# A change to a kernel

A Trainium2 kernel in raw Bass. Each change is traced through the code before it is run; then its result is given, and at the end why.

## The inputs

From the reference program:

~~~python
kernel_name = 'mk_decoder_preln_d1_seqx_r4_ad7e61'
~~~

The reference program's inputs, by name, type and shape:

~~~text
x: float32 [8, 256, 512]
ctx_2048: float32 [8, 256, 512]
L0_attn_Wq: float32 [512, 512]
L0_attn_bq: float32 [512]
L0_attn_Wk: float32 [512, 512]
L0_attn_bk: float32 [512]
L0_attn_Wv: float32 [512, 512]
L0_attn_bv: float32 [512]
L0_attn_Wo: float32 [512, 512]
L0_attn_bo: float32 [512]
L0_xattn_ssm_kernel: float32 [32, 512]
L0_xattn_D: float32 [32]
L0_ffn_Wr: float32 [512, 12]
L0_ffn_br: float32 [12]
L0_ffn_w1: float32 [12, 512, 1280]
L0_ffn_b1: float32 [12, 1280]
L0_ffn_w2: float32 [12, 1280, 512]
L0_ffn_b2: float32 [12, 512]
L0_ffn_Wp1: float32 [512, 256]
L0_ffn_bp1: float32 [256]
L0_ffn_Wp2: float32 [256, 1]
L0_ffn_bp2: float32 [1]
~~~

## The kernel

This version passes the check below. Parts that the changes do not touch are left out, as marked.

~~~python
from contextlib import ExitStack
import concourse.bass as bass
from concourse import mybir
F32 = mybir.dt.float32
F32R = mybir.dt.float32r
I32 = mybir.dt.int32
BF16 = mybir.dt.bfloat16
U32 = mybir.dt.uint32
ACT = mybir.ActivationFunctionType
ALU = mybir.AluOpType
AX_X = mybir.AxisListType.X
P = 128
B, S, D = 8, 256, 512
KD = D // P
TPB = S // P
NT = B * TPB
HEADS = 16
HD = D // HEADS
START, RECENT = 26, 64
NK = START + RECENT
SCALE = float(HD) ** -0.5
EPS = 1e-5
# ... lines 23 to 34 left out
GROUP = 4
# ... lines 36 to 44 left out
WS = KD * FF + KF * D
WC = 512
# ... lines 47 to 60 left out
HALVES = 2
BH = B // HALVES
C_GRP = C_TRASH + 1
NCONST = C_GRP + 2 * BH - 1
def view(ap, off, dims):
    return bass.AP(tensor=ap.tensor, offset=ap.offset + off, ap=[ap.ap[0]] + [list(d) for d in dims])
def bc(ap, n):
    return bass.AP(tensor=ap.tensor, offset=ap.offset, ap=[list(d) for d in ap.ap] + [[0, n]])
class Steps:
    def __init__(self, eng, sem, base=0):
        self.eng, self.sem, self.base, self.n = eng, sem, base, 0
    def do(self, ins):
        self.n += 1
        ins.then_inc(self.sem, 1)
        self.eng.wait_ge(self.sem, self.base + self.n)
def attention(nc, xs, cst, x, wqT, wkT, wvT, woT, bq, bk, bv, bo, consts, qe, taps, diag, kpad):
    with ExitStack() as ctx:
        def sb(name, shape, dt=F32):
            return ctx.enter_context(nc.sbuf_tensor(name, shape, dt))
        def psum(name, shape):
            return ctx.enter_context(nc.psum_tensor(name, shape, F32))
        def sem(name):
            return ctx.enter_context(nc.semaphore(name))
        whi = [sb(n, [P, KD * D], F32R) for n in ("wq_hi", "wk_hi", "wv_hi", "wo_hi")]
        wlo = [sb(n, [P, KD * D], F32R) for n in ("wq_lo", "wk_lo", "wv_lo", "wo_lo")]
# ... lines 86 to 94 stand in the diff
        qkb = sb("qkb", [P, 3, D])
        rc = sb("rc", [P, D])
        rs = sb("rs", [P, D])
        qT = sb("qT", [P, TPB, KD, P])
        kT = sb("kT", [P, KD, NK])
        vv = sb("vv", [NK, D])
        mx = sb("mx", [P, HEADS])
        nmx = sb("nmx", [P, TPB, HEADS])
        pm = sb("pm", [P, TPB, HEADS * NK])
        den = sb("den", [P, TPB, HEADS])
        rden = sb("rden", [P, TPB, HEADS])
        pT = sb("pT", [NK, HEADS * P])
        oh, ol = (sb(n, [P, KD, P], F32R) for n in ("oT_hi", "oT_lo"))
        yo = sb("yo", [P, D])
# ... lines 109 to 115 stand in the diff
        kp = pT[0:SH, 0:KPAD]
        bank = psum("bank", [P, 8, 512])
        ps_t = bank[:, 0]
# ... lines 119 to 125 stand in the diff
        std_ready = sem("std_ready")
        xn_ready = sem("xn_ready")
        w_rounded, w_split = sem("w_rounded_a"), sem("w_split")
        xh_ready, oh_ready = sem("xh_ready_a"), sem("oh_ready")
        xt_done = sem("xt_done")
        qkt_done = sem("qkt_done")
# ... lines 132 to 134 left out
        p_evac = sem("p_evac")
# ... lines 136 to 145 left out
        dve_step = sem("dve_step")
        pool_step = sem("pool_step")
        stats_done = sem("stats_done")
        aggr_done = sem("aggr_done")
# ... lines 150 to 152 left out
        rstd1_ready = sem("rstd1_ready")
        xn1_ready = sem("xn1_ready")
# ... lines 155 to 177 stand in the diff
        @block.sync
        def _(sp):
            xt = x.rearrange("b (t p) d -> p (b t) d", p=P)
            def load_x(i):
                part = slice(TPB * X_PARTS[i][0], TPB * X_PARTS[i][1])
                sp.dma_start(xs[:, part, :], xt[:, part, :]).then_inc(x_in[i], 16)
            def load_w(j, src, done):
                sp.dma_start(raw[j].rearrange("p (k n) -> p k n", k=KD),
                             src.rearrange("(k p) n -> p k n", p=P)).then_inc(done, 16)
            load_x(0)
            load_w(WQ_, wqT, wq_in)
# ... lines 189 to 197 stand in the diff
            sp.wait_ge(pad_ready, 1)
            sp.dma_start(kpad, kp).then_inc(pad_out, 16)
            sp.wait_ge(pad_out, 16)
        @block.scalar
# ... lines 202 to 208 stand in the diff
            def evac(done, n, dst, src):
                act.wait_ge(done, n)
                nc.scalar.activation(dst, src, ACT.Copy).then_inc(t_evac, 1)
            def round_w(j):
                act.wait_ge((wq_in, wk_in, wv_in, wo_in)[j], 16)
                for f in range(2):
                    part = slice(f * KD * D // 2, (f + 1) * KD * D // 2)
                    nc.scalar.activation(whi[j][:, part], raw[j][:, part], ACT.Copy)\
                        .then_inc(w_rounded, 1)
# ... lines 218 to 224 stand in the diff
                evac(qkt_done, 3 * b + t + 1, qT[:, t].rearrange("p k n -> p (k n)"), ps_t[:])
            def evac_k(b):
                evac(qkt_done, 3 * b + 3, kT[:], ps_t[:].rearrange("p (k n) -> p k n", k=KD)[:, :, 0:NK])
            def exps(b, t, halves=(0, 1), at=4):
                for f in halves:
                    act.wait_ge(nmx_ready, 4 * b + 2 * t + f + 1)
                    for s in range(8 * f, 8 * f + 8):
                        last = nc.scalar.activation(pm[:, t, s * NK:(s + 1) * NK],
                                                    bank[:, at + s // 4, (s % 4) * NK:(s % 4 + 1) * NK], ACT.Exp,
                                                    bias=nmx[:, t, s:s + 1], scale=SCALE,
                                                    accum_out=den[:, t, s:s + 1])
                    last.then_inc(exp_done, 1)
            def evac_pt(b, t):
                for f in range(2):
                    act.wait_ge(pt_done, 4 * b + 2 * t + f + 1)
                    nc.scalar.activation(view(pT[:], f * 8 * P, [[4 * P, 2], [1, 4 * P]]),
                                         ps_s[0:NK, 2 * f:2 * f + 2], ACT.Copy).then_inc(pt_evac, 1)
            def evac_n(b):
                act.wait_ge(nt_done, 2 * b + 1)
                nc.scalar.activation(q_tile(qe, b, 0), ps_tile(ps_t), ACT.Copy).then_inc(t_evac, 1)
# ... lines 245 to 266 stand in the diff
            round_w(WQ_)
# ... lines 268 to 284 stand in the diff
            evac_pt(b, 0)
            exps(b, 1, (1,), 0)
            evac_o(b, 0)
            evac_n(b - 1)
            evac_o(b, 1)
            evac_n(b)
        @block.gpsimd
        def _(pool):
            def rope(b, j, steps):
                idx = p_qkv(b, j)
                pool.wait_ge(p_evac, idx + 1)
                n = P if j < 2 else NK
                src = qkb[0:n, j]
# ... lines 298 to 306 left out
                steps.do(nc.gpsimd.tensor_tensor(full(rc[0:n]), full(src), cos, ALU.mult))
                nc.gpsimd.tensor_tensor(pair(out, 0), pair(rc[0:n], 0), pair(rs[0:n], 0), ALU.subtract)
                nc.gpsimd.tensor_tensor(pair(out, 1), pair(rc[0:n], 1), pair(rs[0:n], 1), ALU.add)\
                    .then_inc(roped, 1)
                pool.wait_ge(roped, roped_index(b, j) + 1)
            def roped_index(b, j):
# ... lines 313 to 375 stand in the diff
                    dve.wait_ge(w_rounded, 2 * j + f + 1)
                    nc.vector.tensor_tensor(wlo[j][:, part], raw[j][:, part], whi[j][:, part].bitcast(F32),
                                            ALU.subtract).then_inc(w_split, 1)
# ... lines 379 to 385 stand in the diff
            def low_o(b, t):
                dve.wait_ge(oh_ready, 2 * b + t + 1)
                nc.vector.tensor_tensor(ol[:], ps_o[:], oh[:].bitcast(F32), ALU.subtract).then_inc(o_evac, 1)
            def rope_first(j):
                dve.wait_ge(p_evac, j + 1)
                n = P if j < 2 else NK
                src, half_ = qkb[0:n, j], HD // 2
# ... lines 393 to 398 left out
                nc.vector.tensor_tensor(pair(rs[0:n], 0), pair(src, 1), sin, ALU.mult)
                nc.vector.tensor_tensor(pair(rs[0:n], 1), pair(src, 0), sin, ALU.mult)
                steps.do(nc.vector.tensor_tensor(full(rc[0:n]), full(src), cos, ALU.mult))
# ... lines 402 to 410 stand in the diff
                                            ALU.mult).then_inc(nmx_ready, 1)
            def softmax_sum(b, t, steps, halves=(0, 1)):
                for f in halves:
                    dve.wait_ge(exp_done, 4 * b + 2 * t + f + 1)
                    probs = view(half(pm, t, f), 0, [[NK, 8], [1, NK]])
# ... lines 416 to 428 stand in the diff
            def variance(b):
                dve.wait_ge(stats1_done, TPB * b + TPB)
                settle()
                for t in range(TPB):
                    nc.vector.bn_aggr(mv1[:, t], stats1[:, t]).then_inc(aggr1_done, 1)
                dve.wait_ge(aggr1_done, TPB * b + TPB)
                nc.vector.tensor_scalar(rstd1[:], mv1[:, :, 1], EPS, None, ALU.add).then_inc(var1_ready, 1)
            def normalise_1(b):
                dve.wait_ge(rstd1_ready, b + 1)
                if not isinstance(b, int) or b:
                    dve.wait_ge(nt_done, TPB * b)
                for t in range(TPB):
                    nc.vector.tensor_scalar(xn1[:, t], xs[:, TPB * b + t], mv1[:, t, 0:1], rstd1[:, t:t + 1],
                                            ALU.subtract, ALU.mult).then_inc(xn1_ready, 1)
# ... lines 443 to 521 stand in the diff
                if f == 0:
                    dve.wait_ge(pv_done, 2 * B - 1)
# ... lines 524 to 543 stand in the diff
        @block.tensor
        def _(pe):
            pe.wait_ge(c_in, 16)
            ident = cst[:, C_ID:C_ID + P]
# ... lines 548 to 571 stand in the diff
                        pe.wait_ge(w_split, 2 * j + k // 2 + 1)
                    part = slice(k * D, (k + 1) * D)
                    nc.tensor.matmul(out, hi[k], whi[j][:, part], start=(k == 0), stop=False)
                    nc.tensor.matmul(out, hi[k], wlo[j][:, part], start=False, stop=False)
                lo_wait()
# ... lines 577 to 596 stand in the diff
                    pe.wait_ge(t_evac, t_qk(b, 2) + 1)
                if free is None:
# ... lines 599 to 607 left out
            def p_t(b, t, f):
                pe.wait_ge(p_ready, 4 * b + 2 * t + f + 1)
                for h in range(8 * f, 8 * f + 8):
                    last = nc.tensor.transpose(ps_s[0:NK, h // 4, (h % 4) * P:(h % 4 + 1) * P],
                                               pm[:, t, h * NK:(h + 1) * NK], ident)
                last.then_inc(pt_done, 1)
            def p_v(b, t, last=False):
                if last and t:
                    pe.wait_ge(pt_evac_last, 2)
# ... lines 617 to 623 stand in the diff
                        head, at = 4 * k + g, (4 * g + k) * P
# ... lines 625 to 682 stand in the diff
            pe.wait_ge(exp_done, 4 * b + 3)
            p_v(b, 0)
            pe.wait_ge(pt_evac, 4 * b + 2)
# ... lines 686 to 697 stand in the diff
    with ExitStack() as ctx:
        def sb(name, shape, dt=F32):
            return ctx.enter_context(nc.sbuf_tensor(name, shape, dt))
        def sem(name):
            return ctx.enter_context(nc.semaphore(name))
# ... lines 703 to 709 left out
        stats = sb("stats_c", [P, NT, 6])
        mv = sb("mv_c", [P, NT, 2])
        rstd = sb("rstd_c", [P, NT])
        nmr = sb("nmr_c", [P, NT])
        power = sb("power_c", [P, 1])
        wr_sb = sb("wr_sb", [P, KD, HD])
        br_sb = sb("br_sb", [P, E])
        xn = sb("xn_c", [P, 2, D])
# ... lines 718 to 721 left out
        ps = ctx.enter_context(nc.psum_tensor("ps_b", [P, 8, 512], F32))
# ... lines 723 to 734 left out
        stats_done, aggr = sem("stats_done_c"), sem("aggr_c")
# ... lines 736 to 738 left out
        xt_done = sem("xt_done_c")
# ... lines 740 to 762 left out
        def _(sp):
# ... lines 764 to 774 left out
            def store(n):
                rows = slice(token_tile(n) * P, (token_tile(n) + 1) * P)
                sp.wait_ge(x2_ready, n + 1)
                sp.dma_start(x2d[rows], xs[:, token_tile(n)]).then_inc(x2_out, 16)
                sp.wait_ge(xn_ready, n + 1)
                sp.dma_start(xnd[rows], xn[:, n % 2]).then_inc(xn_out[n % 2], 16)
# ... lines 781 to 787 left out
            sp.dma_start(br_sb[:], br.partition_broadcast(P)).then_inc(small_in, 16)
# ... lines 789 to 804 left out
        def _(pool):
# ... lines 806 to 821 left out
            def inverse_std(n):
                pool.wait_ge(aggr, n + 1)
                r = rstd[:, n:n + 1]
                nc.gpsimd.tensor_scalar(r, mv[:, n, 1:2], EPS, None, ALU.add).then_inc(scaled, 1)
                pool.wait_ge(scaled, 2 * n + 1)
                nc.gpsimd.tensor_tensor(r, r, power[:], ALU.pow).then_inc(rstd_ready, 1)
                pool.wait_ge(rstd_ready, n + 1)
                m = nmr[:, n:n + 1]
                nc.gpsimd.tensor_tensor(m, mv[:, n, 0:1], r, ALU.mult).then_inc(scaled, 1)
# ... lines 831 to 848 left out
        def _(act):
# ... lines 850 to 868 left out
            def normalise(n):
                act.wait_ge(nmr_ready, n + 1)
                if n > 1:
                    act.wait_ge(xt_done, n - 1)
                    act.wait_ge(xn_out[n % 2], 16 * (n // 2))
                nc.scalar.activation(xn[:, n % 2], xs[:, token_tile(n)], ACT.Identity, bias=nmr[:, n:n + 1],
                                     scale=rstd[:, n:n + 1]).then_inc(xn_ready, 1)
            def evac_x(n):
                act.wait_ge(xt_done, n + 1)
                if n >= B:
                    act.wait_ge(lt_done, n // GROUP - 1)
                if n < IN_TURNED:
                    ins = nc.scalar.activation(split_row(xT[:, n % B]), gap_view(1), ACT.Copy)
                else:
                    ins = nc.scalar.activation(xT[:, n % B], ps[:, 2 + n % 2], ACT.Copy)
                ins.then_inc(xt_evac, 1)
                return ins
# ... lines 886 to 927 left out
        def _(pe):
# ... lines 929 to 950 left out
            def sum_t(n):
# ... lines 952 to 956 left out
                for l in range(LB):
                    at = (l * B + b) * S + t * P
                    last = nc.tensor.transpose(sums_slot(n, l), res[:, at:at + P], ident)
                last.then_inc(rt_done, 1)
            def x_t(n):
                pe.wait_ge(xn_ready, n + 1)
                free_banks(HALF + 7 + 2 * n if n < IN_TURNED else SH)
                if n > IN_TURNED + 1:
                    pe.wait_ge(xt_evac, n - 1)
                for k in range(KD):
                    last = nc.tensor.transpose(turned_slot(n, k), xn[:, n % 2, k * P:(k + 1) * P], ident)
                last.then_inc(xt_done, 1)
# ... lines 969 to 1016 left out
        def _(dve):
            v = nc.vector
            def contract(h):
# ... lines 1020 to 1034 left out
                v.tensor_reduce(view(res[:], h * CH, [[S, LB * B], [1, CH]]),
                                view(o, 0, [lb_o, [CH, CH], [1, CH]]), AX_X, ALU.add).then_inc(res_ready, 1)
# ... lines 1037 to 1049 left out
            def take_logits(g):
                dve.wait_ge(logit_done, g + 1)
                first = token_tile(GROUP * g)
# ... lines 1053 to 1075 left out
def route(nc, cst, prob, w_hi, w_lo, split_done, wcat, b2, b2_sb, b2_in, b2_ready, xnd, first, tabs):
    gidx, sidx, wt, eid, tstart_i, wexp = tabs
    gi, xg, gi_ready, g_in = first
    with ExitStack() as ctx:
        def sb(name, shape, dt=F32):
            return ctx.enter_context(nc.sbuf_tensor(name, shape, dt))
        def psum(name, shape):
            return ctx.enter_context(nc.psum_tensor(name, shape, F32))
        def sem(name):
            return ctx.enter_context(nc.semaphore(name))
# ... lines 1086 to 1102 left out
        PLACE, TILE = NT * P, NT * COLS
# ... lines 1104 to 1110 left out
        dve_step = sem("dve_step_r")
# ... lines 1112 to 1120 left out
        def value_hot(k):
            at = 2 * PLACE + (k % 2) * 2 * TILE
# ... lines 1123 to 1183 left out
        def _(dve):
            v = nc.vector
            steps = Steps(dve, dve_step)
# ... lines 1187 to 1294 left out
def experts(nc, cst, w_hi, w_lo, stage, stage_in, split_done, wcat, b2, b2_sb, b2_in, b2_ready, b1_sb, xnd, x2d, x2,
# ... lines 1296 to 1299 left out
    with ExitStack() as ctx:
        def sb(name, shape, dt=F32):
            return ctx.enter_context(nc.sbuf_tensor(name, shape, dt))
        def psum(name, shape):
            return ctx.enter_context(nc.psum_tensor(name, shape, F32))
        def sem(name):
            return ctx.enter_context(nc.semaphore(name))
# ... lines 1307 to 1319 left out
        ps_t = psum("ps_td", [P, 3, 512])
# ... lines 1321 to 1342 left out
        def _(sp):
            def load(e, slot):
                n = first_tile(sp, e - 1, 1)
                row = sp.snap(e * D) if not isinstance(e, int) else e * D
                for c in range(NCHUNK):
                    at = sp.snap(e * (P * WS) + c * WC)
# ... lines 1349 to 1362 left out
            for h in range(HALVES):
                part = slice(h * NT // HALVES, (h + 1) * NT // HALVES)
# ... lines 1365 to 1372 left out
        def _(dve):
            def split(e, c):
                n = e * NCHUNK + c
                at = (e % 2) * WS + c * WC
                hi, lo = (view(w[:], at, [[1, WC]]) for w in (w_hi, w_lo))
# ... lines 1378 to 1405 left out
        def _(pool):
# ... lines 1407 to 1409 left out
            def settle(k):
                nc.gpsimd.tensor_tensor(tick[:, k:k + 1], wt[:, 0:1], wt[:, 0:1], ALU.add)
# ... lines 1412 to 1467 left out
        def _(act):
# ... lines 1469 to 1471 left out
            def evac_x(i):
                act.wait_ge(x_done, i + 1)
                act.wait_ge(xl_ready, i + 1)
                nc.scalar.activation(xf[:], ps_x[:], ACT.Copy)
                nc.scalar.activation(xh[:], ps_x[:], ACT.Copy).then_inc(xh_ready, 1)
# ... lines 1477 to 1515 left out
        def _(pe):
# ... lines 1517 to 1521 left out
            def x_t(i, j, par):
                pe.wait_ge(g_in[par], 16 * j + 16)
                pe.wait_ge(xh_ready, i + 1)
                for k in range(KD):
                    last = nc.tensor.transpose(ps_x[:, k * P:(k + 1) * P], xg[:, par, k * P:(k + 1) * P], ident)
                last.then_inc(x_done, 1)
            def part(w, e, at, n):
# ... lines 1529 to 1581 left out
def finish(nc, cst, x2, x2_in, end, gate, out):
# ... lines 1583 to 1585 left out
    with ExitStack() as ctx:
        def sb(name, shape, dt=F32):
            return ctx.enter_context(nc.sbuf_tensor(name, shape, dt))
        def psum(name):
            return ctx.enter_context(nc.psum_tensor(name, [P, HALVES, 512], F32))
        def sem(name):
            return ctx.enter_context(nc.semaphore(name))
# ... lines 1593 to 1608 left out
        def _(sp):
            dst = out.rearrange("b (t p) d -> p (b t) d", p=P)
# ... lines 1611 to 1693 left out
        def sb(stack, name, shape, dt=F32):
            return stack.enter_context(nc.sbuf_tensor(name, shape, dt))
# ... lines 1696 to 1706 left out
                xs = sb(early, "xs", [P, NT, D])
# ... lines 1708 to 1792 left out
~~~

## The check

Each version is built for the chip and then run in the instruction-level simulator with its race detector on. The run must end, and the outputs must be finite and agree with the reference within bounds. A version can fail by a data race, a semaphore race, a deadlock, NaN or inf, wrong values, a read of memory that it has not written, or a refusal by the build. The simulator fills memory that was never written with NaN and refuses most reads of bytes that still belong to an earlier tile.

## Change 1, to the kernel above

~~~diff
--- before.py
+++ after.py
@@ -86,9 +86,9 @@
         raw = [qe[:, j * KD * D:(j + 1) * KD * D] for j in range(4)]
         WQ_, WK_, WV_, WO_ = range(4)
         bias_q, bias_k, bias_v, bias_o = (sb(n, [P, D]) for n in ("bias_q", "bias_k", "bias_v", "bias_o"))
-        stats = sb("stats", [P, NT, 6])
-        mv = sb("mv", [P, NT, 2])
-        rstd = sb("rstd", [P, NT])
+        stats = sb("stats", [P, TPB, 6])
+        mv = sb("mv", [P, TPB, 2])
+        rstd = sb("rstd", [P, TPB])
         xn = sb("xn", [P, TPB, D])
         xh, xl = (sb(n, [P, TPB, KD, P], F32R) for n in ("xT_hi", "xT_lo"))
         xkh, xkl = (sb(n, [P, KD, NK], F32R) for n in ("xkT_hi", "xkT_lo"))
@@ -109,7 +109,7 @@
         stats1 = sb("stats1", [P, TPB, 6])
         mv1 = sb("mv1", [P, TPB, 2])
         rstd1 = sb("rstd1", [P, TPB])
-        power = sb("power", [P, NT])
+        power = sb("power", [P, TPB])
         turn = sb("turn_a", [P, 1])
         xn1 = sb("xn1", [P, TPB, D])
         dd = sb("dd", [SH, 1])
@@ -119,7 +119,8 @@
         ps_o = bank[:, 1].rearrange("p (k n) -> p k n", k=KD)
         ps_p = bank[:, 2:4]
         ps_s = bank[:, 4:8]
-        X_PARTS = ((0, 1), (1, 2), (2, 4), (4, B))
+        X_PARTS = ((0, 1), (1, 2), (2, 3), (3, B))
+        X_LAST = len(X_PARTS) - 1
         x_in = [sem(f"x_in{i}") for i in range(len(X_PARTS))]
         c_in, wq_in, wk_in, wv_in, wo_in, b_in = (sem(n) for n in ("c_in", "wq_in", "wk_in", "wv_in", "wo_in", "b_in"))
         var_ready = sem("var_ready")
@@ -155,23 +156,45 @@
         nt_done = sem("nt_done")
         power_ready = sem("power_ready")
         taps_in, pad_zero, pad_ready, pad_out = (sem(n) for n in ("taps_in", "pad_zero", "pad_ready", "pad_out"))
+        def static(b, n):
+            return isinstance(b, int) and b < n
         def t_xt(b, t):
-            return (t, 5 + t)[b] if isinstance(b, int) and b < 2 else 7 * b - 4 + t
+            if static(b, 2):
+                return (t, 5 + t)[b]
+            return 7 * b - 4 if t == 0 else 7 * b - 3
         def t_qk(b, j):
-            if isinstance(b, int) and b < 2:
+            if static(b, 2):
                 return 5 * b + 2 + j
-            return 7 * b + (-1, 0, 2)[j]
+            return 7 * b + (-1, 1, 2)[j]
         def t_nt(b, t):
             if not isinstance(b, int) or b < B - 2:
-                return 7 * b + (12, 15)[t]
+                return 7 * b + (12, 14)[t]
             return 7 * B - 4 + 2 * (b - B + 2) + t
+        QKV_BANK, WO_BANK = (0, 1, 0, 1), (0, 1)
         def p_qkv(b, j):
-            return 4 + 6 * (b - 1) + (0, 1, 2, 4)[j] if not isinstance(b, int) or b else j
-        def p_wo(b, t, last):
-            return 4 + 6 * b + (t if last else (3, 5)[t])
-        bank_qkv0, bank_qkv, bank_wo, bank_wo_last = (0, 1, 0, 1), (0, 1, 0, 0), (1, 1), (0, 1)
+            if static(b, 1):
+                return j
+            return 6 * b + (-2, -1, 0, 2)[j]
+        def p_wo(b, t):
+            if static(b, B) and b == B - 1:
+                return 6 * b + 4 + t
+            return 6 * b + (7, 9)[t]
+        def p_before_qkv(b, j):
+            if static(b, 1):
+                return (None, None, 0, 1)[j]
+            if static(b, 2) and j == 0:
+                return p_qkv(0, 2)
+            if static(b, 2) and j == 1:
+                return p_qkv(0, 3)
+            return (p_wo(b - 2, 0), p_wo(b - 2, 1), p_qkv(b, 0), p_qkv(b, 1))[j]
+        def p_before_wo(b, t):
+            if static(b, B) and b == B - 1:
+                return p_wo(b - 1, t)
+            return p_qkv(b + 1, 2 + t)
         def key_part(t):
             return ((0, START, 0), (P - RECENT, P, START))[t]
+        def x_bank(b, t):
+            return bank[:, 4] if static(b, 1) and t == 1 else ps_t[:]
         def half(buf, t, f):
             return buf[:, t, f * 8 * NK:(f + 1) * 8 * NK]
         block = ctx.enter_context(nc.Block())
@@ -189,9 +212,9 @@
             sp.dma_start(dd[:], diag.rearrange("(h a) -> h a", a=1)).then_inc(taps_in, 16)
             sp.wait_ge(pad_zero, 1)
             sp.dma_start(kp[:, P - 1:P - 1 + D], taps).then_inc(taps_in, 16)
-            load_x(1)
             load_w(WK_, wkT, wk_in)
             load_w(WV_, wvT, wv_in)
+            load_x(1)
             load_w(WO_, woT, wo_in)
             load_x(2)
             load_x(3)
@@ -202,7 +225,7 @@
         def _(act):
             act.dma_start(cst[:], consts).then_inc(c_in, 16)
             act.wait_ge(c_in, 16)
-            for t, src in ((bias_q, bq), (bias_k, bk), (bias_v, bv), (bias_o, bo)):
+            for t, src in ((bias_q, bq), (bias_k, bk)):
                 act.dma_start(t[:], src.partition_broadcast(P)).then_inc(b_in, 16)
             act.sem_inc(pt_evac, 1)
             act.sem_inc(o_evac, 1)
@@ -218,7 +241,7 @@
             def evac_x(b, t):
                 lo, hi, at = key_part(t)
                 act.wait_ge(xt_done, 2 * b + t + 1)
-                ps = ps_t[:].rearrange("p (k n) -> p k n", k=KD)
+                ps = x_bank(b, t).rearrange("p (k n) -> p k n", k=KD)
                 nc.scalar.activation(xkh[:, :, at:at + hi - lo], ps[:, :, lo:hi], ACT.Copy)
                 nc.scalar.activation(xh[:, t], ps, ACT.Copy).then_inc(xh_ready, 1)
             def evac_q(b, t):
@@ -245,22 +268,19 @@
             def evac_o(b, t):
                 act.wait_ge(pv_done, 2 * b + t + 1)
                 nc.scalar.activation(oh[:], ps_o[:], ACT.Copy).then_inc(oh_ready, 1)
-            def batch(b, late, x_next, last):
-                if not last:
-                    evac_x(b + 1, 1)
-                exps(b, 0)
+            def batch(b, late, x_next):
+                exps(b, 0, (0,))
+                evac_x(b + 1, 1)
+                exps(b, 0, (1,))
                 evac_pt(b, 0)
                 if late:
                     evac_n(b - 1)
+                exps(b, 1)
+                evac_q(b + 1, 0)
                 evac_o(b, 0)
-                if not last:
-                    evac_q(b + 1, 0)
-                exps(b, 1)
-                if not last:
-                    evac_q(b + 1, 1)
                 evac_pt(b, 1)
-                if not last:
-                    evac_k(b + 1)
+                evac_q(b + 1, 1)
+                evac_k(b + 1)
                 evac_o(b, 1)
                 if x_next:
                     evac_x(b + 2, 0)
@@ -268,17 +288,20 @@
             evac_x(0, 0)
             evac_x(0, 1)
             round_w(WK_)
+            for t, src in ((bias_v, bv), (bias_o, bo)):
+                act.dma_start(t[:], src.partition_broadcast(P)).then_inc(b_in, 16)
+            round_w(WV_)
             evac_q(0, 0)
-            round_w(WV_)
             evac_q(0, 1)
+            evac_k(0)
             round_w(WO_)
-            evac_k(0)
             evac_x(1, 0)
             act.wait_ge(pad_out, 16)
-            batch(0, False, True, False)
-            with act.Fori(1, B - 2) as b:
-                batch(b, True, True, False)
-            batch(B - 2, True, False, False)
+            batch(0, False, True)
+            with act.Fori(1, B - 3) as b:
+                batch(b, True, True)
+            batch(B - 3, True, True)
+            batch(B - 2, True, False)
             b = B - 1
             exps(b, 0)
             exps(b, 1, (0,), 0)
@@ -313,63 +336,63 @@
                 return 3 * b + j
             def inverse_std(b):
                 pool.wait_ge(var1_ready, b + 1)
-                nc.gpsimd.tensor_tensor(rstd1[:], rstd1[:], power[:, 0:TPB], ALU.pow).then_inc(rstd1_ready, 1)
-            def batch(b, late, last):
+                nc.gpsimd.tensor_tensor(rstd1[:], rstd1[:], power[:], ALU.pow).then_inc(rstd1_ready, 1)
+            def first_std(b):
+                pool.wait_ge(var_ready, b + 1)
+                nc.gpsimd.tensor_tensor(rstd[:], rstd[:], power[:], ALU.pow).then_inc(std_ready, 1)
+            def batch(b, late, x_next):
+                if x_next:
+                    first_std(b + 2)
                 if late:
                     inverse_std(b - 1)
-                if not last:
-                    steps = Steps(pool, pool_step, base=3 * b)
-                    for j in range(3):
-                        rope(b + 1, j, steps)
+                steps = Steps(pool, pool_step, base=3 * b)
+                for j in range(3):
+                    rope(b + 1, j, steps)
             nc.gpsimd.memset(kp, 0.0).then_inc(pad_zero, 1)
             nc.gpsimd.memset(power[:], -0.5).then_inc(power_ready, 1)
             pool.wait_ge(power_ready, 1)
-            def first_std(n, lo, hi):
-                pool.wait_ge(var_ready, n + 1)
-                r = rstd[:, lo:hi]
-                nc.gpsimd.tensor_tensor(r, r, power[:, lo:hi], ALU.pow).then_inc(std_ready, 1)
-            first_std(0, 0, TPB)
-            first_std(1, TPB, 2 * TPB)
+            first_std(0)
             pool.wait_ge(c_in, 16)
-            first_std(2, 2 * TPB, 4 * TPB)
-            batch(0, False, False)
-            first_std(3, 4 * TPB, NT)
-            with pool.Fori(1, B - 1) as b:
-                batch(b, True, False)
-            batch(B - 1, True, True)
+            first_std(1)
+            batch(0, False, True)
+            with pool.Fori(1, B - 2) as b:
+                batch(b, True, True)
+            batch(B - 2, True, False)
+            inverse_std(B - 2)
             inverse_std(B - 1)
         @block.vector
         def _(dve):
             steps = Steps(dve, dve_step)
-            def stats_of(i):
-                dve.wait_ge(x_in[i], 16)
-                for n in range(TPB * X_PARTS[i][0], TPB * X_PARTS[i][1]):
-                    nc.vector.bn_stats(stats[:, n], xs[:, n]).then_inc(stats_done, 1)
-            def variance_of(lo, hi):
-                dve.wait_ge(stats_done, hi)
-                for n in range(lo, hi):
-                    nc.vector.bn_aggr(mv[:, n], stats[:, n]).then_inc(aggr_done, 1)
-                dve.wait_ge(aggr_done, hi)
-                nc.vector.tensor_scalar(rstd[:, lo:hi], mv[:, lo:hi, 1], EPS, None, ALU.add).then_inc(var_ready, 1)
+            def stats_of(b, t):
+                part = min(b, X_LAST) if isinstance(b, int) else X_LAST
+                dve.wait_ge(x_in[part], 16)
+                nc.vector.bn_stats(stats[:, t], xs[:, TPB * b + t]).then_inc(stats_done, 1)
+            def variance_of(b):
+                dve.wait_ge(stats_done, TPB * b + TPB)
+                settle()
+                for t in range(TPB):
+                    nc.vector.bn_aggr(mv[:, t], stats[:, t]).then_inc(aggr_done, 1)
+                dve.wait_ge(aggr_done, TPB * b + TPB)
+                nc.vector.tensor_scalar(rstd[:], mv[:, :, 1], EPS, None, ALU.add).then_inc(var_ready, 1)
             def settle():
                 nc.vector.tensor_tensor(turn[:], bias_o[:, 0:1], bias_o[:, 0:1], ALU.add)
             def normalise(b, t):
-                if not isinstance(b, int) or b:
+                dve.wait_ge(std_ready, b + 1)
+                if not static(b, 1):
                     dve.wait_ge(xt_done, 2 * b + t - 1)
-                i = 2 * b + t
-                nc.vector.tensor_scalar(xn[:, t], xs[:, i], mv[:, i, 0:1], rstd[:, bass.ds(i, 1)],
+                nc.vector.tensor_scalar(xn[:, t], xs[:, TPB * b + t], mv[:, t, 0:1], rstd[:, t:t + 1],
                                         ALU.subtract, ALU.mult).then_inc(xn_ready, 1)
-            def add_bias(b, j, bank):
+            def add_bias(b, j):
                 dve.wait_ge(qkv_done, 4 * b + j + 1)
                 n = P if j < 2 else NK
-                if not isinstance(b, int) or b:
+                if not static(b, 1):
                     if j < 3:
                         dve.wait_ge(qkt_done, 3 * b + j - 2)
                     else:
                         dve.wait_ge(pv_done, 2 * b)
                 dst = vv[:] if j == 3 else qkb[0:n, j]
                 bias = (bias_q, bias_q, bias_k, bias_v)[j]
-                nc.vector.tensor_tensor(dst, ps_p[0:n, bank], bias[0:n], ALU.add).then_inc(p_evac, 1)
+                nc.vector.tensor_tensor(dst, ps_p[0:n, QKV_BANK[j]], bias[0:n], ALU.add).then_inc(p_evac, 1)
             def split_w(j):
                 for f in range(2):
                     part = slice(f * KD * D // 2, (f + 1) * KD * D // 2)
@@ -379,7 +402,7 @@
             def low_x(b, t):
                 lo, hi, at = key_part(t)
                 dve.wait_ge(xh_ready, 2 * b + t + 1)
-                ps = ps_t[:].rearrange("p (k n) -> p k n", k=KD)
+                ps = x_bank(b, t).rearrange("p (k n) -> p k n", k=KD)
                 nc.vector.tensor_tensor(xkl[:, :, at:at + hi - lo], ps[:, :, lo:hi],
                                         xkh[:, :, at:at + hi - lo].bitcast(F32), ALU.subtract)
                 nc.vector.tensor_tensor(xl[:, t], ps, xh[:, t].bitcast(F32), ALU.subtract).then_inc(t_evac, 1)
@@ -402,9 +425,9 @@
                 nc.vector.tensor_tensor(pair(src, 0), pair(rc[0:n], 0), pair(rs[0:n], 0), ALU.subtract)
                 nc.vector.tensor_tensor(pair(src, 1), pair(rc[0:n], 1), pair(rs[0:n], 1), ALU.add).then_inc(roped, 1)
                 dve.wait_ge(roped, j + 1)
-            def softmax_top(b, t, steps, at=4):
+            def softmax_top(b, t, steps, halves=(0, 1), at=4):
                 dve.wait_ge(s_done, 2 * b + t + 1)
-                for f in range(2):
+                for f in halves:
                     sc = view(bank[:], (at + 2 * f) * 512, [[512, 2], [NK, 4], [1, NK]])
                     steps.do(nc.vector.tensor_reduce(view(mx[:], 8 * f, [[4, 2], [1, 4]]), sc, AX_X, ALU.max))
                     nc.vector.tensor_scalar(nmx[:, t, 8 * f:8 * f + 8], mx[:, 8 * f:8 * f + 8], -SCALE, None,
@@ -416,13 +439,11 @@
                     d, rd = den[:, t, 8 * f:8 * f + 8], rden[:, t, 8 * f:8 * f + 8]
                     steps.do(nc.vector.reciprocal(rd, d))
                     nc.vector.tensor_tensor(probs, probs, bc(rd, NK), ALU.mult).then_inc(p_ready, 1)
-            def residual(b, t, last, steps):
+            def residual(b, t, steps):
                 dve.wait_ge(wo_done, 2 * b + t + 1)
                 i = 2 * b + t
-                bank = (bank_wo_last if last else bank_wo)[t]
-                ins = nc.vector.tensor_tensor(yo[:], ps_p[:, bank], bias_o[:], ALU.add)
-                ins.then_inc(p_evac, 1)
-                dve.wait_ge(p_evac, p_wo(b, t, last) + 1)
+                nc.vector.tensor_tensor(yo[:], ps_p[:, WO_BANK[t]], bias_o[:], ALU.add).then_inc(p_evac, 1)
+                dve.wait_ge(p_evac, p_wo(b, t) + 1)
                 steps.do(nc.vector.tensor_tensor(xs[:, i], xs[:, i], yo[:], ALU.add))
                 settle()
                 nc.vector.bn_stats(stats1[:, t], xs[:, i]).then_inc(stats1_done, 1)
@@ -443,79 +464,81 @@
             def evac_n(b):
                 dve.wait_ge(nt_done, TPB * b + TPB)
                 nc.vector.tensor_copy(q_tile(qe, b, 1), ps_tile(ps_t)).then_inc(t_evac, 1)
-            def batch(b, late, x_next, last, steps):
-                softmax_top(b, 0, steps)
-                if isinstance(b, int) and b == 0:
-                    low_x(1, 0)
-                if not last:
-                    low_x(b + 1, 1)
-                if isinstance(b, int) and b == 0:
+            def batch(b, late, x_next, more, steps):
+                first = not late
+                if not first:
+                    add_bias(b, 3)
+                softmax_top(b, 0, steps, (0,))
+                if not first:
+                    low_o(b - 1, 1)
+                low_x(b + 1, 0)
+                softmax_top(b, 0, steps, (1,))
+                if not first:
+                    residual(b - 1, 1, steps)
+                low_x(b + 1, 1)
+                if first:
+                    split_w(WV_)
+                    dve.wait_ge(b_in, 64)
+                softmax_sum(b, 0, steps, (0,))
+                if first:
+                    add_bias(b, 3)
+                else:
+                    variance(b - 1)
+                softmax_sum(b, 0, steps, (1,))
+                if first:
+                    stats_of(2, 0)
+                    stats_of(2, 1)
+                    variance_of(2)
+                add_bias(b + 1, 0)
+                if not first:
+                    normalise_1(b - 1)
+                add_bias(b + 1, 1)
+                softmax_top(b, 1, steps)
+                add_bias(b + 1, 2)
+                if first:
                     split_w(WO_)
-                    stats_of(2)
-                    variance_of(2 * TPB, 4 * TPB)
-                    dve.wait_ge(std_ready, 3)
                 if x_next:
                     normalise(b + 2, 0)
+                if more:
+                    stats_of(b + 3, 0)
+                if x_next:
                     normalise(b + 2, 1)
-                if late:
-                    variance(b - 1)
-                softmax_sum(b, 0, steps)
-                if not last:
-                    add_bias(b + 1, 0, bank_qkv[0])
-                    add_bias(b + 1, 1, bank_qkv[1])
-                if late:
-                    normalise_1(b - 1)
-                if not last:
-                    add_bias(b + 1, 2, bank_qkv[2])
-                softmax_top(b, 1, steps)
+                softmax_sum(b, 1, steps)
+                if not first:
+                    evac_n(b - 1)
+                if more:
+                    stats_of(b + 3, 1)
                 low_o(b, 0)
-                softmax_sum(b, 1, steps)
-                residual(b, 0, last, steps)
-                if late:
-                    evac_n(b - 1)
-                if not last:
-                    add_bias(b + 1, 3, bank_qkv[3])
-                low_o(b, 1)
-                if x_next:
-                    low_x(b + 2, 0)
-                residual(b, 1, last, steps)
-            stats_of(0)
-            variance_of(0, TPB)
-            dve.wait_ge(std_ready, 1)
-            normalise(0, 0)
-            normalise(0, 1)
+                if more:
+                    variance_of(b + 3)
+                residual(b, 0, steps)
+            def first_norm(b):
+                for t in range(TPB):
+                    stats_of(b, t)
+                variance_of(b)
+                for t in range(TPB):
+                    normalise(b, t)
+            first_norm(0)
             split_w(WQ_)
             low_x(0, 0)
             low_x(0, 1)
             dve.wait_ge(taps_in, 32)
             nc.vector.tensor_tensor(kp[:, P - 1:P], kp[:, P - 1:P], dd[:], ALU.add).then_inc(pad_ready, 1)
-            stats_of(1)
-            variance_of(TPB, 2 * TPB)
+            split_w(WK_)
             dve.wait_ge(c_in, 16)
-            dve.wait_ge(b_in, 64)
-            add_bias(0, 0, bank_qkv0[0])
-            rope_first(0)
-            split_w(WK_)
-            add_bias(0, 1, bank_qkv0[1])
-            rope_first(1)
-            split_w(WV_)
-            add_bias(0, 2, bank_qkv0[2])
-            rope_first(2)
-            dve.wait_ge(std_ready, 2)
-            normalise(1, 0)
-            normalise(1, 1)
-            add_bias(0, 3, bank_qkv0[3])
+            dve.wait_ge(b_in, 32)
+            for j in range(3):
+                add_bias(0, j)
+                rope_first(j)
+            first_norm(1)
+            batch(0, False, True, True, steps)
             per_batch = 10
-            head = Steps(dve, dve_step, base=steps.n)
-            batch(0, False, True, False, head)
-            stats_of(3)
-            variance_of(4 * TPB, NT)
-            dve.wait_ge(std_ready, 4)
-            with dve.Fori(1, B - 2) as b:
-                loop = Steps(dve, dve_step, base=steps.n + per_batch * b)
-                batch(b, True, True, False, loop)
+            with dve.Fori(1, B - 3) as b:
+                loop = Steps(dve, dve_step, base=steps.n + per_batch * (b - 1))
+                batch(b, True, True, True, loop)
             assert loop.n == per_batch, loop.n
-            tail = Steps(dve, dve_step, base=steps.n + per_batch * (B - 2))
+            tail = Steps(dve, dve_step, base=steps.n + per_batch * (B - 4))
+            batch(B - 3, True, True, False, tail)
             batch(B - 2, True, False, False, tail)
             def take_pt(f):
                 dve.wait_ge(pt_done, 4 * B - 1 + f)
@@ -524,20 +547,26 @@
                 nc.vector.tensor_copy(view(pT[:], f * 8 * P, [[4 * P, 2], [1, 4 * P]]), ps_s[0:NK, 2 * f:2 * f + 2])\
                     .then_inc(pt_evac_last, 1)
             b = B - 1
-            softmax_top(b, 0, tail)
-            softmax_top(b, 1, tail, 0)
+            add_bias(b, 3)
+            softmax_top(b, 0, tail, (0,))
+            low_o(b - 1, 1)
+            softmax_top(b, 0, tail, (1,))
+            residual(b - 1, 1, tail)
+            softmax_sum(b, 0, tail, (0,))
+            softmax_top(b, 1, tail, (0,), 0)
+            softmax_sum(b, 0, tail, (1,))
+            softmax_top(b, 1, tail, (1,), 0)
             variance(b - 1)
-            softmax_sum(b, 0, tail)
             softmax_sum(b, 1, tail, (0,))
             normalise_1(b - 1)
             take_pt(0)
             low_o(b, 0)
             softmax_sum(b, 1, tail, (1,))
             take_pt(1)
-            residual(b, 0, True, tail)
+            residual(b, 0, tail)
             evac_n(b - 1)
             low_o(b, 1)
-            residual(b, 1, True, tail)
+            residual(b, 1, tail)
             variance(B - 1)
             normalise_1(B - 1)
             evac_n(B - 1)
@@ -548,24 +577,27 @@
             def free_t(idx):
                 if not isinstance(idx, int) or idx:
                     pe.wait_ge(t_evac, idx)
-            def free_p(idx):
-                if not isinstance(idx, int) or idx > 1:
-                    pe.wait_ge(p_evac, idx - 1)
-            def transposes(idx, done, src, rows):
-                free_t(idx)
+            def free_p(before):
+                if before is not None:
+                    pe.wait_ge(p_evac, before + 1)
+            def transposes(done, src, rows, out):
                 for k in range(KD):
-                    last = nc.tensor.transpose(ps_t[:, k * P:k * P + rows], src[0:rows, k * P:(k + 1) * P],
+                    last = nc.tensor.transpose(out[:, k * P:k * P + rows], src[0:rows, k * P:(k + 1) * P],
                                                ident[0:rows, 0:rows])
                 last.then_inc(done, 1)
             def x_t(b, t):
                 pe.wait_ge(xn_ready, 2 * b + t + 1)
-                transposes(t_xt(b, t), xt_done, xn[:, t], P)
+                if not static(b, 1):
+                    free_t(t_xt(b, t))
+                transposes(xt_done, xn[:, t], P, x_bank(b, t))
             def qk_t(b, j):
                 pe.wait_ge(roped, 3 * b + j + 1)
-                transposes(t_qk(b, j), qkt_done, qkb[:, j], P if j < 2 else NK)
+                free_t(t_qk(b, j))
+                transposes(qkt_done, qkb[:, j], P if j < 2 else NK, ps_t)
             def n_t(b, t):
                 pe.wait_ge(xn1_ready, 2 * b + t + 1)
-                transposes(t_nt(b, t), nt_done, xn1[:, t], P)
+                free_t(t_nt(b, t))
+                transposes(nt_done, xn1[:, t], P, ps_t)
             def three_terms(out, hi, lo, j, first, lo_wait):
                 for k in range(KD):
                     if first and k % 2 == 0:
@@ -577,20 +609,19 @@
                 for k in range(KD):
                     last = nc.tensor.matmul(out, lo[k], whi[j][:, k * D:(k + 1) * D], start=False, stop=(k == KD - 1))
                 return last
-            def project(b, j, bank):
-                free_p(p_qkv(b, j))
+            def project(b, j):
+                free_p(p_before_qkv(b, j))
                 t = 1 if j else 0
                 pe.wait_ge(xh_ready, 2 * b + t + 1)
                 n = P if j < 2 else NK
                 hi, lo = ([a[:, j, k] if j < 2 else c[:, k] for k in range(KD)] for a, c in ((xh, xkh), (xl, xkl)))
-                three_terms(ps_p[0:n, bank], hi, lo, (WQ_, WQ_, WK_, WV_)[j], isinstance(b, int) and b == 0,
+                three_terms(ps_p[0:n, QKV_BANK[j]], hi, lo, (WQ_, WQ_, WK_, WV_)[j], static(b, 1),
                             lambda: pe.wait_ge(t_evac, t_xt(b, t) + 1)).then_inc(qkv_done, 1)
-            def w_o(b, t, last):
-                free_p(p_wo(b, t, last))
+            def w_o(b, t):
+                free_p(p_before_wo(b, t))
                 pe.wait_ge(oh_ready, 2 * b + t + 1)
                 hi, lo = ([a[:, k] for k in range(KD)] for a in (oh, ol))
-                three_terms(ps_p[:, (bank_wo_last if last else bank_wo)[t]], hi, lo, WO_,
-                            isinstance(b, int) and b == 0,
+                three_terms(ps_p[:, WO_BANK[t]], hi, lo, WO_, static(b, 1) and t == 0,
                             lambda: pe.wait_ge(o_evac, 2 * b + t + 2)).then_inc(wo_done, 1)
             def scores(b, t, free=None, at=4):
                 if t == 0:
@@ -617,7 +648,7 @@
                 else:
                     pe.wait_ge(pt_evac, 4 * b + 2 * t + 3)
                 if t == 0:
-                    pe.wait_ge(p_evac, 4 + 6 * b)
+                    pe.wait_ge(p_evac, p_qkv(b, 3) + 1)
                 pe.wait_ge(o_evac, 2 * b + t + 1)
                 for k in range(KD):
                     for g in range(4):
@@ -625,58 +656,52 @@
                         last = nc.tensor.matmul(ps_o[g * HD:(g + 1) * HD, k], vv[:, head * HD:(head + 1) * HD],
                                                 pT[:, at:at + P], start=True, stop=True)
                 last.then_inc(pv_done, 1)
-            def batch(b, late, x_next, last):
-                scores(b, 0)
-                if isinstance(b, int) and b == 0:
-                    x_t(1, 0)
-                if not last:
-                    x_t(b + 1, 1)
-                    project(b + 1, 0, bank_qkv[0])
-                    project(b + 1, 1, bank_qkv[1])
+            def batch(b, late, x_next):
+                if late:
+                    w_o(b - 1, 1)
+                x_t(b + 1, 1)
+                if not late:
+                    project(b, 3)
+                project(b + 1, 0)
+                project(b + 1, 1)
                 p_t(b, 0, 0)
                 p_t(b, 0, 1)
-                if not last:
-                    project(b + 1, 2, bank_qkv[2])
                 if late:
                     n_t(b - 1, 0)
                 scores(b, 1)
+                project(b + 1, 2)
                 p_v(b, 0)
-                if not last:
-                    qk_t(b + 1, 0)
-                w_o(b, 0, last)
-                if not last:
-                    qk_t(b + 1, 1)
+                qk_t(b + 1, 0)
+                project(b + 1, 3)
                 p_t(b, 1, 0)
-                if not last:
-                    project(b + 1, 3, bank_qkv[3])
                 if late:
                     n_t(b - 1, 1)
                 p_t(b, 1, 1)
-                if not last:
-                    qk_t(b + 1, 2)
+                qk_t(b + 1, 1)
+                w_o(b, 0)
+                qk_t(b + 1, 2)
                 p_v(b, 1)
+                scores(b + 1, 0)
                 if x_next:
                     x_t(b + 2, 0)
-                w_o(b, 1, last)
             x_t(0, 0)
             x_t(0, 1)
-            project(0, 0, bank_qkv0[0])
-            project(0, 1, bank_qkv0[1])
-            project(0, 2, bank_qkv0[2])
-            qk_t(0, 0)
-            project(0, 3, bank_qkv0[3])
-            qk_t(0, 1)
-            qk_t(0, 2)
-            batch(0, False, True, False)
+            for j in range(3):
+                project(0, j)
+            for j in range(3):
+                qk_t(0, j)
+            scores(0, 0)
+            x_t(1, 0)
+            batch(0, False, True)
             with pe.Fori(1, B - 2) as b:
-                batch(b, True, True, False)
-            batch(B - 2, True, False, False)
+                batch(b, True, True)
+            batch(B - 2, True, False)
             def four_banks_free():
                 pe.wait_ge(t_evac, t_qk(B - 1, 2) + 1)
-                pe.wait_ge(p_evac, p_wo(B - 2, 1, False) + 1)
+                pe.wait_ge(p_evac, p_wo(B - 2, 1) + 1)
                 pe.wait_ge(o_evac, 2 * B - 1)
             b = B - 1
-            scores(b, 0)
+            w_o(b - 1, 1)
             scores(b, 1, four_banks_free, 0)
             p_t(b, 0, 0)
             p_t(b, 0, 1)
@@ -686,12 +711,12 @@
             p_t(b, 1, 0)
             n_t(b - 1, 0)
             pe.wait_ge(exp_done, 4 * b + 4)
-            w_o(b, 0, True)
+            w_o(b, 0)
             pe.wait_ge(pt_evac, 4 * b + 3)
             p_t(b, 1, 1)
             n_t(b - 1, 1)
             p_v(b, 1, True)
-            w_o(b, 1, True)
+            w_o(b, 1)
             n_t(b, 0)
             n_t(b, 1)
 def convolution(nc, xs, cst, qe, res, ctx_rev, kpad, prob, wr, br, b1, b1_sb, x2d, xnd, acc):
~~~

### Trace

1. The diff, in order.
   - `stats`, `mv`, `rstd`, `power` shrink from NT to TPB columns.
   - `X_PARTS` regroups and `X_LAST` is new.
   - Index maps `t_xt`, `t_qk`, `t_nt`, `p_qkv`, `p_wo` change. `p_before_qkv`, `p_before_wo`, `QKV_BANK`, `WO_BANK` and `x_bank` (bank 4 for x_t(0,1)) are new.
   - SP: `load_x(1)` moves after WV.
   - ACT: only `bias_q` and `bias_k` load first. `bias_v` and `bias_o` load after `round_w(WK_)`. The batch is reordered.
   - Pool: `first_std` runs per batch.
   - DVE: `variance_of` gains `settle()`, the `b_in` waits become 32 and then 64, and the batch is reordered.
   - PE: `project(b, 3)` of batch 0 and `w_o(b-1, 1)` move into the next batch's body. `scores(b+1, 0)` moves to the end of the previous one.

2. Does ps_t numbering follow the PE order? The order is x_t(0,*) 0,1; qk_t(0,*) 2,3,4; x_t(1,0) 5; x_t(1,1) 6; qk_t(1,*) 7,8,9; x_t(2,0) 10; x_t(2,1) 11; n_t(0,0) 12; qk_t(2,0) 13; n_t(0,1) 14; qk_t(2,1) 15; qk_t(2,2) 16. The formulas give 7·2-4=10, 11, 12, 13, 14, 15, 16. The tail gives x_t(7,1)=46, n_t(5,0)=47, qk 48, n 49, qk 50,51, then 52 to 55 from the last `t_nt` branch. All match. Bank 4, used by x_t(0,1), is freed before scores(0,0) by `pe.wait_ge(t_evac, t_qk(b, 2) + 1)`, which is 5.

3. Does p_evac agree with the DVE order? add_bias(0,0..3) gives 0 to 3, (1,0..2) gives 4,5,6, residual(0,0) 7, add_bias(1,3) 8, residual(0,1) 9, (2,0) 10. `p_qkv(1,·)` is 4,5,6,8 and `p_wo(0,·)` is 7,9. The last batch has p_qkv(7,3)=44, p_wo(6,1)=45 and p_wo(7,·)=46,47. Bank predecessors also fit: project(2,0) in bank 0 waits for p_wo(0,0), and w_o(0,1) in bank 1 waits for p_qkv(1,3).

4. DVE step counts: softmax_top 2+2, softmax_sum 2+2, residual 1+1 make 10, equal to `per_batch`. The loop covers b=1..4, so base `per_batch * (B - 4)` for the tail is 40, which is four trips. Correct.

5. Reuse of the shrunk `rstd` and `mv`: `variance_of(b+3)` waits on `stats_done` for a `bn_stats` issued after both `normalise(b+2, t)` on DVE, and those waited on `std_ready`, so DVE's reads and Pool's power have finished. `power[:]` is now [P, TPB], the same shape as `rstd[:]` and `rstd1[:]`. This closes.

6. What does the `settle()` added to `variance_of` read? It is `tensor_tensor(turn[:], bias_o[:, 0:1], bias_o[:, 0:1], ALU.add)`. Before the change it ran only from `variance` and `residual`, behind `dve.wait_ge(b_in, 64)`. Now `first_norm(0)` is the first DVE work: stats_of(0,0), stats_of(0,1), `wait_ge(stats_done, 2)`, then `settle()`. No `b_in` wait precedes it.

   ACT now issues the bias_o DMA after evac_x(0,0), evac_x(0,1) and `round_w(WK_)`. evac_x(0,0) waits for `xt_done` 1, which needs x_t(0,0), which needs `xn_ready` from normalise(0,0), which DVE issues after this settle and after `wait_ge(aggr_done, 2)`. So on every schedule this read comes before the DMA that first fills `bias_o` has been issued. No printed line writes `bias_o` earlier. It is a read of unwritten SBUF, which the simulator holds as NaN. No printed line reads `turn`.

7. The second call is in `first_norm(1)`. DVE has waited only for `b_in` 32. The bias_o DMA may be queued, in flight or done, since `round_w(WK_)` precedes it on ACT and nothing carries its completion to DVE until `dve.wait_ge(b_in, 64)` inside batch 0. That read and the DMA write are unordered: a data race as well.

8. Can `b_in` 32 be met by other increments? Four DMAs share the semaphore. The bias_v and bias_o DMAs are issued without ACT waiting for 32. The Trainium skill's DMA page warns that when DMAs in flight share one semaphore, early engine completions of a later one can fill the count. So part of bias_v's increments can stand in for bias_k's. This is a possible semaphore race, met after step 6.

9. Does the deferred project(0,3) still read batch 0? It takes `xkh` and `xkl`, single buffers. PE order is x_t(1,0), x_t(1,1), project(0,3). In batch 0 DVE runs low_x(1,0) and low_x(1,1) before `split_w(WV_)`, and project(0,3) waits for `w_split` 5, which that split raises. low_x(1,1) waited for `xh_ready` 4, so ACT had already rewritten `xkh` with batch 1's keys. project(0,3) is therefore ordered after the overwrite, and `vv` of batch 0 is built from batch 1's tokens. That gives finite but wrong values, seen only at the output. For later b, project(b+1,3) precedes x_t(b+2,0), so the fault is confined to batch 0.

10. Deadlock at the start? DVE's split_w(WV_) needs `round_w(WV_)`, which ACT runs before evac_q(0,0). PE's project(0,3) waits only on work that DVE and ACT issue without needing project(0,3). No cycle is found here.

11. Ranking: step 6 is certain and is met in the first DVE instructions. Steps 7 and 8 come later in the prologue, and step 9 shows only in the final comparison. The forecast is a failure by a read of `bias_o` before anything has written it. The detector's report of step 7's race, or the NaN itself, is the likeliest other label.

Verdict before the run: it reads memory that it has not written, or goes out of bounds (chance of passing: 4 in 100).

### Result

The version read memory that it had not written, or went out of bounds.

~~~text
RuntimeError: Attempt to read data for sbuf tensor bias_o (id: 28) accessed memory that's uninitialized
~~~

## Trying a fix

Step 6 found it: `first_norm(0)` reaches the new `settle()`, which reads `bias_o`, the message's tensor, while its DMA is still unissued. A written, waited operand is needed; `xs` tile 0 qualifies. Steps 8 and 9 describe separate faults, `b_in` 32 and `project(0, 3)`, mended here too.

~~~diff
--- before.py
+++ after.py
@@ -289,4 +289,5 @@
             evac_x(0, 1)
             round_w(WK_)
+            act.wait_ge(b_in, 32)
             for t, src in ((bias_v, bv), (bias_o, bo)):
                 act.dma_start(t[:], src.partition_broadcast(P)).then_inc(b_in, 16)
@@ -376,5 +377,5 @@
                 nc.vector.tensor_scalar(rstd[:], mv[:, :, 1], EPS, None, ALU.add).then_inc(var_ready, 1)
             def settle():
-                nc.vector.tensor_tensor(turn[:], bias_o[:, 0:1], bias_o[:, 0:1], ALU.add)
+                nc.vector.tensor_tensor(turn[:], xs[:, 0, 0:1], xs[:, 0, 0:1], ALU.add)
             def normalise(b, t):
                 dve.wait_ge(std_ready, b + 1)
@@ -478,5 +479,4 @@
                 low_x(b + 1, 1)
                 if first:
-                    split_w(WV_)
                     dve.wait_ge(b_in, 64)
                 softmax_sum(b, 0, steps, (0,))
@@ -531,4 +531,5 @@
                 add_bias(0, j)
                 rope_first(j)
+            split_w(WV_)
             first_norm(1)
             batch(0, False, True, True, steps)
@@ -661,6 +662,4 @@
                     w_o(b - 1, 1)
                 x_t(b + 1, 1)
-                if not late:
-                    project(b, 3)
                 project(b + 1, 0)
                 project(b + 1, 1)
@@ -692,4 +691,5 @@
                 qk_t(0, j)
             scores(0, 0)
+            project(0, 3)
             x_t(1, 0)
             batch(0, False, True)
~~~

`stats_of(0, t)` waits for `x_in[0]` before `settle()`, and every later write of `xs` tile 0 is waited through `steps.do`. ACT issues the last two biases after `b_in` 32. `project(0, 3)` now precedes `x_t(1, 0)`, so `xkh` still holds batch 0; `split_w(WV_)` moves ahead of `first_norm(1)` to avoid a deadlock. Semaphore counts keep their order. The left-out part of `scores` and the reordered loop remain the risk. Chance of passing: 77 in 100.

The patched version passed the check.

The run confirms that the combined patch passes; it was not run on a chip, and no hunk was tested alone. The patch cures the fault: `settle()` now reads `xs`, loaded behind `x_in[0]`. By the printed lines `stats` would serve as well, since every `settle()` comes after a `stats_done` wait that covers its last write (not run). Given up are ACT's freedom to issue the late bias loads before `b_in` 32 and the deferral of `split_w(WV_)` and `project(0, 3)` into batch 0's body.

## Why change 1 failed

The check asks that every byte `settle()` reads has been written first, whether or not the result is used. Before the change the `b_in` wait of 64 stood ahead of every `settle()`, as step 6 says; the new call in `variance_of` first runs, from `first_norm(0)` and `first_norm(1)`, ahead of that wait.

On a chip this read alone would likely be harmless, because its result goes to `turn`, which no printed line reads (not run).

The trace in hindsight. The forecast was right, and step 6 decided it. Step 1 is false in this: "`project(b, 3)` of batch 0 and `w_o(b-1, 1)` move into the next batch's body" holds only for `w_o`; `project(0, 3)` moves into batch 0's own body, as step 9 has it. The failing run settles step 6 only.

Steps 7 to 9 were not tested by any run alone, and the patched version lacks all three faults. On step 8, the later increments of `b_in` were ordered neither after DVE's wait for 32 nor after the increments that it counts; ACT's new wait supplies the second order. Step 9 holds: the wait is `w_split` 2·2+0+1=5, raised after `low_x(1, 1)` waited for `xh_ready` 4, and by this order the fault would give wrong values on a chip too (not run).

To carry over. When an instruction is added to a helper, or the load of its operand is deferred, check at every call, the earliest first, that the read is ordered after the write of the operand; a discarded result does not excuse the read in the simulator.
